# A change to a kernel

A Trainium2 kernel in raw Bass. Each change is traced through the code before it is run; then its result is given, and at the end why.

## The inputs

The reference program's inputs, by name, type and shape:

~~~text
x: float32 [6250, 256]
src: int32 [200000]
dst: int32 [200000]
L0_gnn_W: float32 [256, 256]
L0_gnn_b: float32 [256]
L0_mix_Wqkv: float32 [768, 256]
L0_mix_ln1_g: float32 [256]
L0_mix_ln1_b: float32 [256]
L0_mix_W1: float32 [256, 256]
L0_mix_b1: float32 [256]
L0_mix_W2: float32 [256, 256]
L0_mix_b2: float32 [256]
L0_mix_ln2_g: float32 [256]
L0_mix_ln2_b: float32 [256]
L0_ffn_gate_w: float32 [256, 8]
L0_ffn_gate_b: float32 [8]
L0_ffn_w1: float32 [8, 256, 1024]
L0_ffn_b1: float32 [8, 1024]
L0_ffn_w2: float32 [8, 1024, 256]
L0_ffn_b2: float32 [8, 256]
~~~

## The kernel

This version passes the check below. Parts that the changes do not touch are left out, as marked.

~~~python
from contextlib import ExitStack
import concourse.bass as bass
from concourse import mybir
ACT = mybir.ActivationFunctionType
ALU = mybir.AluOpType
AX = mybir.AxisListType
F32 = mybir.dt.float32
F32R = mybir.dt.float32r
F16 = mybir.dt.float16
I32 = mybir.dt.int32
U32 = mybir.dt.uint32
I16 = mybir.dt.int16
P = 128
D = 256
NEXP = 8
# ... lines 16 to 21 left out
PAD_SLOTS = 1 << 20
# ... lines 23 to 30 left out
class Streams:
# ... lines 32 to 45 left out
    def wait(self, eng, *tokens):
        seen = self.waited.setdefault(eng, {})
        for token in tokens:
            if token is None or seen.get(token[0], 0) >= token[1]:
                continue
            seen[token[0]] = token[1]
            self.at[eng] = max(self.at[eng], self.end.get(token, 0.0) + LAT)
            self.prog[eng].append(lambda x, s=self.sems[token[0]], v=token[1]: x.wait_ge(s, v))
    def do(self, eng, fn, *tokens, us=None):
        self.wait(eng, *tokens)
        self.prog[eng].append(fn)
        self.at[eng] += us or USUAL[eng]
    def op(self, eng, fn, *tokens, us=None):
        self.wait(eng, *tokens)
        self.count[eng] = self.count.get(eng, 0) + 1
        self.prog[eng].append(lambda x, s=self.sems[eng]: fn(x).then_inc(s, 1))
        self.at[eng] += us or USUAL[eng]
        self.end[eng, self.count[eng]] = self.at[eng]
        return eng, self.count[eng]
    def dma(self, eng, name, fn, *tokens, us=0.5):
        self.wait(eng, *tokens)
        self.count[name] = self.count.get(name, 0) + 16
        self.prog[eng].append(lambda x, s=self.sems[name]: fn(x).then_inc(s, 16))
# ... lines 69 to 72 left out
    def last(self, name):
        return (name, self.count[name]) if self.count.get(name) else None
    def play(self, eng, engine):
        for fn in self.prog[eng]:
# ... lines 77 to 83 left out
    def add(self, key, make, cond=lambda: True):
        self.items.append((key, cond, make))
# ... lines 86 to 107 left out
def interleave(S, threads, until=lambda: False):
# ... lines 109 to 114 left out
class Rounds(Streams):
# ... lines 116 to 122 left out
    def wait(self, eng, *tokens):
        seen = self.waited.setdefault(eng, {})
        for token in tokens:
            if token is None or seen.get(token[0], 0) >= token[1]:
                continue
            seen[token[0]] = token[1]
            self.prog[eng].append((None, lambda x, s=self.sems[token[0]], v=token[1]: x.wait_ge(s, v), None, 0))
    def do(self, eng, fn, *tokens):
        self.wait(eng, *tokens)
        self.prog[eng].append((self.tag, fn, None, 0))
    def signalling(self, eng, name, n, fn, tokens):
        self.wait(eng, *tokens)
        self.count[name] = self.count.get(name, 0) + n
        s = self.sems[name]
        self.prog[eng].append((self.tag, lambda x: fn(x).then_inc(s, n), s, n))
        return name, self.count[name]
    def op(self, eng, fn, *tokens):
        return self.signalling(eng, eng, 1, fn, tokens)
    def dma(self, eng, name, fn, *tokens):
        return self.signalling(eng, name, 16, fn, tokens)
    def play(self, eng, x, nc, filled, units):
        prog, cuts = self.prog[eng], self.cuts[eng]
        for tag, fn, _, _ in prog[:cuts[0]]:
            fn(x)
        filled = filled(x) if filled else None
        def emit(part, empty):
            due = []
            for tag, fn, sem, n in part:
                if tag in empty:
                    if sem is not None:
                        if due and due[-1][0] is sem:
                            due[-1][1] += n
                        else:
                            due.append([sem, n])
# ... lines 157 to 170 left out
        for part, tags in parts:
# ... lines 172 to 179 left out
def build(nc, dims, xp, eds, srcf, dstf, blast, gnn_w, gnn_b, wqkvt, ln1_g, ln1_b, w1t, b1, w2t, b2,
          ln2_g, ln2_b, gate_w, gate_b, fw1, fb1, fw2, fb2, out):
    N, E, NT, NP, RW, CAP = (dims[k] for k in ("N", "E", "NT", "NP", "RW", "CAP"))
    NCH, ND = dims["NCH"], dims["ND"]
    NBE = -(-NCH // EB)
    NPAIR = -(-NT // 2)
    NROW = P * RW
    EC = RW * ROW
    NSLOT = -(-CAP // P)
# ... lines 189 to 194 left out
    KEYS = NSLOT * NEXP
# ... lines 196 to 200 left out
    qd = nc.dram_tensor("qd", [NPAIR, P, 2, D], F32).ap()
    turns = sorted([((k + 1) / ND, 0) for k in range(ND)] + [((k + 1) / (NPAIR - ND), 1) for k in range(NPAIR - ND)])
    GD = [g for g, (_, kind) in enumerate(turns) if kind == 0]
    GG = [g for g, (_, kind) in enumerate(turns) if kind == 1]
    cuts = list(range(0, NPAIR, 11))
    if len(cuts) > 1 and NPAIR - cuts[-1] < 6:
        cuts[-1] = NPAIR - 3
    GROUPS = list(zip(cuts, cuts[1:] + [NPAIR]))
    MB = 3
    GW = 2 * max(b - a for a, b in GROUPS)
    def pair(g):
        return list(range(2 * g, min(2 * g + 2, NT)))
    def rows(ap, g):
        ts = pair(g)
# ... lines 215 to 217 left out
    DT = [t for g in GD for t in pair(g)]
    GT = [t for g in GG for t in pair(g)]
    outer = ExitStack()
    with outer:
        def sbo(name, shape, dt):
            return outer.enter_context(nc.sbuf_tensor(name, shape, dt))
        ident = sbo("ident", [P, P], F32)
        ones = sbo("ones", [P, P], F32)
        tri16 = sbo("tri16", [P, P], F16)
        ones16 = sbo("ones16", [P, P], F16)
# ... lines 228 to 235 stand in the diff
        bank = [outer.enter_context(nc.psum_tensor(f"bank{i}", [P, 512], F32)) for i in range(8)]
        names = ["sp", "pool", "act", "dve", "pe"]
        dmas = (["blast", "dst", "dst1", "src", "srcg", "w", "bc", "d16", "near", "out", "accz"]
                + [f"x{i}" for i in range(XR)] + [f"row{i}" for i in range(8)]
# ... lines 240 to 244 left out
        hand = {n: outer.enter_context(nc.semaphore(f"g_{n}"))
                for n in ("go", "col", "row", "idxp", "eq", "sum", "new", "tab", "acc", "put", "done", "join")}
        with ExitStack() as ctx:
            def sb(name, shape, dt):
                return ctx.enter_context(nc.sbuf_tensor(name, shape, dt))
# ... lines 250 to 253 left out
            adj = hw[:, :, :].rearrange("p a b -> p (a b)").bitcast(F16).rearrange("p (k r d) -> p k r d", k=2, r=NT)
            scr = max(NT * 2 * D, 13 * EC + 2 + 8 * ROW + NT * ROW)
            tbl_ = sr("tbl", [P, scr], F16)
            tbl = tbl_[:, 0:NT * 2 * D].rearrange("p (r c) -> p r c", r=NT)
            used = 0
            def scratch(n, dt):
                nonlocal used
                size = n * (2 if dt == I32 else 1)
# ... lines 262 to 272 left out
            nears = scratch(2 * (EC + ROW), F16).rearrange("p (c k j) -> p c k j", c=RW + 1, k=2)
# ... lines 274 to 279 left out
            gw = sb("gw", [P, 2, NEXP], F32)
            gbc = sb("gbc", [P, NEXP], F32)
            iota16 = sb("iota16", [P, P], F16)
            iota1 = sb("iota1", [P, P], F16)
            iotar = sb("iotar", [P, 2 * NT], F16)
            ident16 = sb("ident16", [P, P], F16)
            lower = sb("lower", [P, P], F16)
            mhalf = sb("mhalf", [P, 8], F32)
            kve = [sb(f"kve{s}", [P, 2, 132], F32R) for s in "hl"]
            flag = sb("flag", [1, 1], I32)
            start_i = sb("start_i", [P, NT + 1], I32)
# ... lines 291 to 295 left out
            deg = sb("deg", [P, NT], F32)
            rden = sb("rden", [P, 2, 2, 4], F32)
            dinv = sb("dinv", [P, NT], F32)
            dup = sb("dup", [P, NT], F32)
# ... lines 300 to 306 stand in the diff
            def wk(alloc, name, n, dt=F32):
                return [alloc(f"{name}{i}", [P, 2, D], dt) for i in range(n)]
            wraw = sa("wraw", [P, 2, 3 * D], F32)
            wgt.update({n: [sa(f"{n}{s}", [P, 2, D], F32R) for s in "hl"] for n in ("wq", "wk", "wg", "wv")})
# ... lines 311 to 316 left out
            bls = sa("bls", [P, RW], I32)
            blh = sa("blh", [P, RW], I32)
            bll = sa("bll", [P, RW], I32)
            bl2 = [sa(f"bl2{i}", [P, RW, 2], F16) for i in range(2)]
# ... lines 321 to 323 left out
            less = sa("less", [P, 7, ROW], F16)
            ptr = sa("ptr", [P, NT + 1], F32)
            bad = sa("bad", [P, 3], F32)
# ... lines 327 to 344 left out
            def dve_rsqrt(S, v, y, t, tok):
# ... lines 346 to 348 left out
                for _ in range(3):
                    tok = S.op("dve", lambda x: x.tensor_tensor(t, y, y, ALU.mult), tok, us=0.1)
                    tok = S.op("dve", lambda x: x.scalar_tensor_tensor(t, t, -0.5, v, ALU.mult, ALU.mult), tok, us=0.1)
                    tok = S.op("dve", lambda x: x.scalar_tensor_tensor(y, t, 1.5, y, ALU.add, ALU.mult), tok, us=0.1)
# ... lines 353 to 361 left out
            def matmuls(S, jobs, *tok, us=None):
                for n, (o, l, r, s, e) in enumerate(jobs):
                    fn = lambda x, o=o, l=l, r=r, s=s, e=e: x.matmul(o, l, r, start=s, stop=e)
                    if n + 1 < len(jobs):
                        S.do("pe", fn, *tok, us=us)
                    else:
                        return S.op("pe", fn, *tok, us=us)
# ... lines 369 to 378 left out
            def ramp(ap, *pattern, base=0, cm=0):
                return S.op("pool", lambda x: x.iota(ap, [list(p) for p in pattern], base=base, channel_multiplier=cm,
                                                     allow_small_or_imprecise_dtypes=True))
            fill = lambda ap, v, *tok: S.op("pool", lambda x: x.memset(ap, v), *tok)
# ... lines 383 to 394 left out
            def constants():
                yield "pool", None
                for m in ("shift", "wrap", "first"):
                    fill(cst[m][:, :], 0.0)
                fill(ident16[:, :], 0.0)
                yield "pool", None
                for m in (tri16, ones16, valid, head, lower):
                    fill(m[:, :], 1.0)
                yield "pool", None
                ramp(iota1[:, :], (1, P), base=1)
                a = ramp(iotar[:, :], (0, 2), (1, NT), base=1)
                yield "pool", a
                fill(iotar[0:64, NT:2 * NT], -1.0, a)
                fill(iotar[64:P, 0:NT], -1.0, a)
# ... lines 409 to 413 left out
                sel(tri16, ALU.is_ge, 0.0, 0, -1, [[1, P]], a)
                sel(lower, ALU.is_gt, 0.0, 0, 1, [[-1, P]], a)
                yield "pool", None
                free["valid"] = sel(valid, ALU.is_ge, 0.0, VLAST - 1, -1, [[0, 1]], a)
                a = sel(head, ALU.is_ge, 0.0, 0, 1, [[-32, 4]], a)
                yield "pool", a
                free["head"] = sel(head, ALU.is_ge, 0.0, 31, -1, [[32, 4]], a)
                fill(cst["first"][0:1, :], 1.0, a)
                fill(cst["wrap"][0:1, P - 1:P], 1.0, a)
# ... lines 423 to 437 stand in the diff
            t_bl = S.dma("sp", "blast", lambda x: x.dma_start(bls[:, :], blast.rearrange("(p c) -> p c", p=P)), us=0.1)
            load_x(0)
            t_w = S.dma("sp", "w", lambda x: x.dma_start(wraw[:, :, :], wqkvt.rearrange("(c p) o -> p c o", p=P)), us=3.0)
            for g in range(1, min(3, NPAIR)):
                load_x(g)
            t_dst = S.dma("sp", "dst", lambda x: x.dma_start(dstw, bass.AP(dstf.tensor, 0, [[EC, P], [1, EC + 1]])), us=3.0)
            for g in range(3, min(5, NPAIR)):
                load_x(g)
            t_src = S.dma("sp", "src", lambda x: x.dma_start(srcs, bass.AP(srcf.tensor, 0, [[EC, P], [1, EC + ROW]])), us=3.0)
            for g in range(5, min(XR, NPAIR)):
# ... lines 448 to 451 left out
            for i, src in enumerate((ln1_b, b2)):
                S.dma("sp", "bc", lambda x, i=i, src=src: x.dma_start(lbs[:, i, :], src.rearrange("(a n) -> a n", a=1).partition_broadcast(64)))
            for dst_, src in ((b1c[:, :], b1), (lnc[:, :, 0], ln1_g), (lnc[:, :, 1], ln1_b)):
                S.dma("sp", "bc", lambda x, dst_=dst_, src=src: x.dma_start(dst_, cols(src), allow_slow_non_contiguous=True))
            t_bc = S.dma("sp", "bc", lambda x: x.dma_start(gw[:, :, :], gate_w.rearrange("(c p) e -> p c e", p=P)))
            def onehot(S, out, k, w, ramp_, val, *tok, us=None):
                return S.op("dve", lambda x: x.tensor_tensor(
                    out.rearrange("p k (w t) -> p k w t", t=2),
                    ramp_.rearrange("p (w t) -> p w t", t=2).unsqueeze(1).to_broadcast([P, k, w // 2, 2]),
                    val.unsqueeze(2).to_broadcast([P, k, w // 2, 2]), ALU.is_equal), *tok, us=us)
            def ended():
                ohs = srcl.bitcast(F16)[:, 0:RW * P].rearrange("p (c k) -> p c k", c=RW)
# ... lines 464 to 544 left out
                free["bad"] = S.op("dve", lambda x: x.tensor_reduce(bad[:, 1:2], dstn, AX.X, ALU.max), a, us=1.8)
# ... lines 546 to 562 left out
                    free["one"] = S.op("dve", lambda x, i=i: x.tensor_copy(xtok[0][i][:, :, D], ones[:, 0:2]), a, us=0.08)
# ... lines 564 to 566 left out
            ends = {b - 1: (a, b) for a, b in groups}
# ... lines 568 to 616 left out
            def project(g):
# ... lines 618 to 620 left out
                jobs = []
# ... lines 622 to 628 left out
                jobs = []
# ... lines 630 to 636 left out
                jobs = []
# ... lines 638 to 693 left out
            def sums(g):
                jobs = []
# ... lines 696 to 766 left out
            th = {n: Thread(b) for n, b in (("sums", 0.36), ("halves", 0.23), ("keys", 0.07), ("keep", 0.11), ("queries", 0.31),
# ... lines 768 to 784 left out
            def heads():
# ... lines 786 to 796 left out
                jobs = []
# ... lines 798 to 813 left out
            for e in ("act", "sp", "pe", "pool", "dve"):
                S.wait(e, free["kv"], *[S.last(n) for n in ("dve", "act", "pool", "pe", "near", "d16", "q0", "q1", "tab")])
# ... lines 816 to 835 left out
            b2s = weight("b2s", [P, NEXP, D], F32)
            b1s = weight("b1s", [P, NEXP, HID // P], F32)
# ... lines 838 to 841 left out
            ews[1][1] = [halfw(1, s, 1) for s in range(2)]
            ews[0][1][1] = halfw(1, 1, 0)
            ews[0][0] = [halfw(0, s, 0) for s in range(2)]
            pad(XB + TB)
# ... lines 846 to 858 stand in the diff
            lst = sb("lst", [P, 2, 2, 2, ROW], F16)
            sel2 = sb("sel2", [P, 2, 2, ROW, 2], F16)
            ohs = sb("ohs", [P, 2, NB, P], F16)
            ohr = sb("ohr", [P, 2, NB, 2 * NT], F16)
            ring = sb("ring", [P, RING, 2 * D], F16)
            ohe = sb("ohe", [P, 2, EB, P], F16)
            edb = sb("edb", [P, 2, NCH, 2], I32)
            dl2 = sb("dl2", [P, 2, NCH, 2], F16)
# ... lines 867 to 895 left out
            def attend(S, g, did):
# ... lines 897 to 910 left out
                for j in range(nj):
                    jobs = []
# ... lines 913 to 937 left out
            def mixer(S, g, did):
                ts = pair(g)
                nj, n = len(ts), len(ts) * P
                wide = lambda v: bc[v][:, :].unsqueeze(1).to_broadcast([P, nj, D])
# ... lines 942 to 950 left out
                jobs = []
# ... lines 952 to 967 left out
                jobs = []
# ... lines 969 to 976 left out
                t_p = b
# ... lines 978 to 988 left out
            def closing(S, g, did, agg, key, t_agg):
# ... lines 990 to 1008 left out
                else:
                    for j, t in enumerate(ts):
# ... lines 1011 to 1019 left out
                jobs = []
                for j in range(nj):
                    jobs += [(BW[:, j * 8:(j + 1) * 8], vb[:, c2, j * P:(j + 1) * P], gw[:, c2, :], c2 == 0, c2 == 1) for c2 in range(2)]
                yield "pe", b
                b = free["vb"] = matmuls(S, jobs, b, t_bc)
                yield "dve", b
                free["BW"] = free["logits"] = S.op("dve", lambda x: x.tensor_tensor(
                    logits[:, ts[0]:ts[-1] + 1, :], BW[:, 0:nj * 8].rearrange("p (j e) -> p j e", j=nj),
                    gbc[:, :].unsqueeze(1).to_broadcast([P, nj, NEXP]), ALU.add), b, us=0.1)
            def route(S, lo, hi, bank_free, next_bank, t_ev):
                w = hi - lo
# ... lines 1031 to 1158 stand in the diff
                wants = lambda *names: [lambda n=n: over(n) for n in names]
                raw = []
                for k, n in enumerate(("w1raw", "w2raw")):
                    yield "sp", *wants(n)
                    raw.append(load_expert(S, k, 0, over(n)))
                for k in range(2):
                    for h in range(4):
# ... lines 1166 to 1169 left out
                        b = S.op("dve", lambda x, hi=hi, lo=lo, src=src: x.tensor_tensor(lo, src, hi.bitcast(F32), ALU.subtract), a,
# ... lines 1171 to 1175 left out
            def table_again(S, tok):
                used = {}
                tb = [xrb[i][:, :, :].rearrange("p a b -> p (a b)").bitcast(F16).rearrange("p (k j c) -> p k j c", k=2, j=2)
                      for i in range(2)]
                for g in range(NPAIR):
                    buf = tb[(g // 2) % 2][:, g % 2]
                    for j, t in enumerate(pair(g)):
# ... lines 1183 to 1188 left out
            def fast(S):
                t_adj, t_nb, t_sel, t_used, t_dense = {}, {}, {}, {}, {}
                t_mm, t_ev, t_oh, t_rows = {}, {}, {}, {}
# ... lines 1192 to 1195 left out
                def bank_free():
                    return t_ev.get(taken[0] - 2, False) if taken[0] >= 2 else None
                def next_bank():
                    taken[0] += 1
                    return taken[0] - 1, (MM0, MM1)[taken[0] % 2]
# ... lines 1201 to 1205 left out
                def prepare(s):
# ... lines 1207 to 1224 left out
                    k, bk = next_bank()
# ... lines 1226 to 1244 left out
                def adjacency(s):
                    t = DT[s]
                    g, j = divmod(t, 2)
                    k2 = GD.index(g)
                    half = lambda lo, hi: adj[:, k2 % 2, :, j * P:(j + 1) * P].rearrange("p r (h i) -> p i h r", h=2)[:, lo:hi]
                    for q, (lo, hi) in enumerate(batches):
                        kq = (s * nbatch + q) % 2
                        for i in range(lo, hi, KB):
                            w = min(KB, hi - i)
                            yield "pe", emitted(t_oh, (s, q)), bank_free
                            k, bk = next_bank()
                            jobs = [(bk[:, m * 2 * NT:(m + 1) * 2 * NT], ohs[:, kq, i - lo + m, :], ohr[:, kq, i - lo + m, :], True, True)
# ... lines 1257 to 1315 left out
                def chunks(g):
                    ts = pair(g)
                    for j, t in enumerate(ts):
# ... lines 1319 to 1325 left out
                    for j, t in enumerate(ts):
# ... lines 1327 to 1338 left out
                                else:
                                    S.do("pe", fn, t_ring[m, k], t_ohe[m, k // EB])
                    t_sum[g] = t_put[number[GT.index(ts[-1]), NCH - 1]]
                th = {n: Thread(b) for n, b in (("close", 0.01), ("second", 0.03), ("first", 0.01), ("sum", 0.01), ("fetch", 0.32),
                                                ("edge", -0.37), ("gather", -0.48), ("prep", 1.36), ("build", 0.04), ("mark", 0.7),
                                                ("hot", -0.02), ("load", -0.87), ("route", 0.35), ("dense", -0.04))}
                when = lambda *c: (lambda: all(k < 0 or k in th[n].done for n, k in c))
                for g in range(NPAIR):
                    th["first"].add(g, lambda g=g: attend(S, g, did), when(("second", g - 2)))
                    th["second"].add(g, lambda g=g: mixer(S, g, did), lambda g=g: ("xh", g) in did and when(("close", g - 3))())
                    if g in GD:
                        k = GD.index(g)
                        th["close"].add(g, lambda g=g, k=k: closing(S, g, did, (AG0, AG1)[k % 2], ("AG", k % 2), t_dense[k]), lambda k=k: k in t_dense)
                        th["dense"].add(k, lambda k=k: dense(k), lambda k=k: k < 2 or ("AG", GD[k - 2]) in did)
                    else:
                        n = GG.index(g)
                        th["close"].add(g, lambda g=g: closing(S, g, did, AG2, ("AG", 2), t_sum[g]), lambda g=g: g in t_sum)
                        th["sum"].add(g, lambda g=g: chunks(g), lambda n=n: n == 0 or ("AG", GG[n - 1]) in did)
                    for lo, hi in GROUPS:
                        if g + 1 == hi:
                            th["route"].add(lo, lambda lo=lo, hi=hi: route(S, pair(lo)[0], pair(hi - 1)[-1] + 1, bank_free, next_bank, t_ev),
                                            when(("close", hi - 1)))
                for q in range(len(DT)):
                    for n, fn in (("fetch", fetch), ("prep", prepare), ("hot", hots), ("build", adjacency)):
                        th[n].add(q, lambda fn=fn, q=q: fn(q))
                for m in range(len(GT)):
                    th["edge"].add(m, lambda m=m: edges(m))
                    th["mark"].add(m, lambda m=m: marks(m))
                th["gather"].add(0, gathers)
# ... lines 1368 to 1375 left out
                th["load"].add(0, lambda: first_expert(S, over))
                interleave(S, list(th.values()))
            def general(S):
# ... lines 1379 to 1383 left out
                for g in range(NPAIR):
                    t_z = S.dma("sp", "accz", lambda x, g=g: x.dma_start(rows(acc, g), z[:, 0:len(pair(g)), 0:D]), a)
                t_src = S.dma("sp", "src", lambda x: x.dma_start(srcs, bass.AP(srcf.tensor, 0, [[EC, P], [1, EC + ROW]])))
                t_dst = S.dma("sp", "dst", lambda x: x.dma_start(dstw, bass.AP(dstf.tensor, 0, [[EC, P], [1, EC + 1]])))
                S.wait("dve", t_src, t_dst)
                S.op("dve", lambda x: x.tensor_scalar(lo7, dsts, 127, None, ALU.bitwise_and))
                a = S.op("dve", lambda x: x.tensor_scalar(hi7, dsts, 7, None, ALU.arith_shift_right))
                S.wait("dve", a)
# ... lines 1392 to 1396 left out
                def deg_dve(x):
                    with x.Fori(0, EC) as i:
# ... lines 1399 to 1401 left out
                        x.tensor_copy(hcol[:, 0:1], hi7[:, bass.ds(i, 1)]).then_inc(hand["col"], 1)
                        x.wait_ge(hand["col"], 1)
                        x.sem_clear(hand["col"])
                        x.tensor_scalar(o1, iota16[:, :], dcol[:, 0:1], None, ALU.is_equal)
                        x.tensor_scalar(o2, iota16[:, :], hcol[:, 0:1], None, ALU.is_equal).then_inc(hand["eq"], 1)
# ... lines 1407 to 1418 left out
                S.wait("dve", t_z)
                drain(norms(S, ncol, a))
                t_tab = table_again(S, S.last("dve"))
                S.wait("pool", t_z, *t_tab)
                S.wait("dve", *t_tab)
                S.wait("pe", S.last("dve"))
                wide = xnb[:, 0, 0:P]
# ... lines 1426 to 1433 left out
                S.wait("pool", a)
                S.wait("dve", a)
# ... lines 1436 to 1442 left out
                def agg_dve(x):
                    with x.Fori(0, EC) as i:
# ... lines 1445 to 1447 left out
                        x.tensor_copy(wide, dc.to_broadcast([P, P])).then_inc(hand["col"], 1)
# ... lines 1449 to 1460 left out
                def agg_pe(x):
                    with x.Fori(0, EC) as i:
                        take(x, "col")
                        x.matmul(bank[6][:, 0:P], wide, ident[:, :], start=True, stop=True).then_inc(hand["sum"], 1)
# ... lines 1465 to 1467 left out
                def agg_pool(x):
                    x.sem_inc(hand["go"], 1)
                    with x.Fori(0, EC) as i:
                        take(x, "idxp")
                        x.indirect_dma_start(rowt, None, tab, bass.IndirectOffsetOnAxis(ap=srcc.bitcast(U32), axis=0)).then_inc(hand["tab"], 16)
                        x.indirect_dma_start(accb, None, acc, bass.IndirectOffsetOnAxis(ap=di, axis=0),
                                             bounds_check=NP - 1, oob_is_err=False).then_inc(hand["acc"], 16)
                        take(x, "put")
                        x.indirect_dma_start(acc, bass.IndirectOffsetOnAxis(ap=di, axis=0), new, None,
                                             bounds_check=NP - 1, oob_is_err=False).then_inc(hand["done"], 16)
# ... lines 1478 to 1483 left out
                S.wait("dve", t_acc)
                S.wait("pe", t_acc)
                did = {}
                used = {}
                for g in range(NPAIR):
# ... lines 1489 to 1498 left out
                    for lo, hi in GROUPS:
                        if g + 1 == hi:
                            drain(route(S, pair(lo)[0], pair(hi - 1)[-1] + 1, lambda: None, lambda: (0, MM0), {}))
                drain(first_expert(S, lambda name: used[NPAIR - 1]))
# ... lines 1503 to 1509 left out
            for s in (F, G):
                s.wait("sp", *[s.last(f"xr{i}") for i in range(2)], *[s.last(f"tw{i}") for i in range(3)], s.last("accz"),
# ... lines 1512 to 1522 left out
def experts(nc, dims, lead, join, bank, ident, token, mprob, used_units, xr, ewr, ews, b1s, b2s, fw1, fw2, out):
    N, NT, CAP = dims["N"], dims["NT"], dims["CAP"]
    NSLOT = -(-CAP // P)
    KEYS = NSLOT * NEXP
    HC = HID // P
    RB, OB = 12, 3
    AHEAD = 3
    NU = -(-NSLOT // 2)
    UNITS = [(e, u) for e in range(NEXP) for u in range(NU)]
    blocks = lambda u: [b for b in (2 * u, 2 * u + 1) if b < NSLOT]
    with ExitStack() as ctx:
        def sb(name, shape, dt):
            return ctx.enter_context(nc.sbuf_tensor(name, shape, dt))
# ... lines 1536 to 1538 left out
        S = Rounds(sems)
# ... lines 1540 to 1543 left out
        y1 = sb("y1", [P, 2, D], F32)
        sm = sb("sm", [P, 2, D], F32)
        fin = sb("fin", [P, 2, D], I32)
        ng = sb("ng", [P, 2, D], F32)
        obuf = sb("obuf", [P, OB, 2, D], F32)
        dv = lambda fn, *tok: S.op("dve", fn, *(tok or (S.last("dve"),)))
        for e in S.prog:
            S.do(e, lambda x: x.wait_ge(join, 5))
        t_fill = S.op("pool", lambda x: x.memset(obuf[:, :, :, :].rearrange("p a b c -> p (a b c)"), 0.0))
        S.wait("dve", t_fill)
        toks = lambda key: token[:, key:key + 1]
        S.cut()
        t_rb, t_xs, t_ws, t_raw, t_out, t_ob, t_h, t_y, t_used, free = ({} for _ in range(10))
        slot = lambda i: (2 * i) % RB
        def fetch(i):
            e, u = UNITS[i]
            for j, b in enumerate(blocks(u)):
                k = slot(i) + j
                t_rb[i, j] = S.dma("pool", f"rb{k}", lambda x, k=k, key=e * NSLOT + b: x.indirect_dma_start(
                    rbuf[:, k, :], None, xr, bass.IndirectOffsetOnAxis(ap=toks(key), axis=0)),
                    t_out.get(i - RB // 2))
        def tokens(i):
            n = len(blocks(UNITS[i][1]))
            tp = bank[i % 2]
            jobs = [(tp[:, c * D + j * P:c * D + (j + 1) * P], rbuf[:, slot(i) + j, c * P:(c + 1) * P]) for j in range(n) for c in range(2)]
            S.wait("pe", free.get(("tp", i % 2)), *[t_rb[i, j] for j in range(n)])
            for o, s in jobs[:-1]:
                S.do("pe", lambda x, o=o, s=s: x.transpose(o, s, ident[:, :]))
            a = S.op("pe", lambda x: x.transpose(jobs[-1][0], jobs[-1][1], ident[:, :]))
# ... lines 1573 to 1575 left out
            t_xs[i] = free["tp", i % 2] = S.op("dve", lambda x: x.tensor_tensor(xl, tv, xh.bitcast(F32), ALU.subtract), a, free.get(("xs", i % 2)))
        def products(todo, *tok):
            S.wait("pe", *tok)
# ... lines 1579 to 1582 left out
        def hidden(i, q):
# ... lines 1584 to 1590 left out
            t_m = products(todo, t_xs[i], t_ws.get((e, 0)), free.get(("h", q)))
# ... lines 1592 to 1613 left out
        def results(i):
# ... lines 1615 to 1618 left out
            yv, sv, fv, gv, o, x2 = y1[:, 0:n, :], sm[:, 0:n, :], fin[:, 0:n, :], ng[:, 0:n, :], obuf[:, i % OB, 0:n, :], rbuf[:, slot(i):slot(i) + n, D:2 * D]
# ... lines 1620 to 1647 left out
        nothing = lambda: iter(())
# ... lines 1649 to 1680 left out
        S.wait("sp", *[S.last(f"ob{i}") for i in range(2 * OB)])
# ... lines 1682 to 1729 left out
~~~

## The check

Each version is built for the chip and then run in the instruction-level simulator with its race detector on. The run must end, and the outputs must be finite and agree with the reference within bounds. A version can fail by a data race, a semaphore race, a deadlock, NaN or inf, wrong values, a read of memory that it has not written, or a refusal by the build. The simulator fills memory that was never written with NaN and refuses most reads of bytes that still belong to an earlier tile.

## Change 1, to the kernel above

~~~diff
--- before.py
+++ after.py
@@ -228,8 +228,8 @@
         valid = sbo("valid", [P, 1], F32)
         logits = sbo("logits", [P, NT, NEXP], F32)
         base = sbo("base", [P, NEXP], F32)
-        mtok = sbo("mtok", [P, KEYS], F32)
-        mprob = sbo("mprob", [P, KEYS], F32)
+        meta = sbo("meta", [P, 2, KEYS], F32)
+        mprob, mtok = meta[:, 0, :], meta[:, 1, :]
         token = sbo("token", [P, KEYS], U32)
         used_units = sbo("units", [1, NEXP], I32)
         cnt = sbo("cnt", [1, NEXP], F32)
@@ -300,7 +300,8 @@
             ddn = sb("ddn", [P, NT], F32)
             ncol = [sb(f"ncol{i}", [P, NT], F32) for i in range(2)]
             order = sb("order", [P, NEXP], F32)
-            tokv = sb("tokv", [P, NT, 2, 2], F16)
+            tokf = sb("tokf", [P, NT], F32)
+            limit = sb("limit", [P, NEXP], F32)
             ctxa = ExitStack()
             def sa(name, shape, dt):
                 return ctxa.enter_context(nc.sbuf_tensor(name, shape, dt))
@@ -423,15 +424,15 @@
                 free["const"] = fill(ptr[:, NT:NT + 1], float(E))
                 yield "pool", None
                 ramp(order[:, :], (-1, NEXP), base=NEXP)
-                ramp(tokv[:, :, 0, :], (P, NT), (0, 2), base=-P * (NT - 1))
-                ramp(tokv[:, :, 1, :], (0, 2 * NT), base=1 - P, cm=1)
-                fill(base[:, :], 0.0)
+                ramp(tokf[:, :], (P, NT), base=1 - NP, cm=1)
+                ramp(base[:, :], (NSLOT * P, NEXP))
+                ramp(limit[:, :], (NSLOT * P, NEXP), base=CAP)
                 a = fill(pick[:, :], 0.0)
                 a = fill(pick[0:1, :], 1.0, a)
                 free["pick"] = fill(pick[32:33, :], 1.0, a)
                 S.wait("pool", free["pick"])
-                fill(mtok[:, :], float(NP - 1))
-                fill(mprob[:, :], 0.0)
+                fill(mtok, float(NP - 1))
+                fill(mprob, 0.0)
             t_x = {}
             def load_x(g, *tok):
                 t_x[g] = S.dma("sp", f"x{g % XR}", lambda x: x.dma_start(xbuf[:, g % XR, 0:len(pair(g)), :], rows(xp, g)), *tok, us=1.0)
@@ -846,13 +847,12 @@
             hot = sb("hot", [P, GW, NEXP], F32)
             hot16 = sb("hot16", [P, GW, NEXP], F16)
             offs = sb("offs", [P, GW, NEXP], F32)
-            col = {n: sb(f"c_{n}", [P, GW], F32) for n in ("a", "b", "c", "d", "pos", "bad", "lo", "hi")}
-            posi = [sb(f"posi{i}", [P, GW], I32) for i in range(3)]
-            vals = sb("vals", [P, GW, 5, 2], F16)
-            code = [sb(f"code{i}", [P, GW, 2], F16) for i in range(2)]
-            mlo = sb("mlo", [P, MB, P], F16)
-            mhi = sb("mhi", [P, MB, KEYS], F16)
-            mrhs = sb("mrhs", [P, MB, 5, KEYS], F16)
+            col = {n: sb(f"c_{n}", [P, GW], F32) for n in ("a", "b")}
+            posi = sb("posi", [P, 3, GW], I32)
+            codes = sb("codes", [P, 2, GW], F32)
+            t_code, taken_codes = {}, [0]
+            mlo = sb("mlo", [P, MB, P], F32)
+            mhi = sb("mhi", [P, MB, 2, KEYS], F32)
             nbr = sb("nbr", [P, 3, 2, 2, ROW], F16)
             msk = sb("msk", [P, 2, 2, ROW], F16)
             mrg = sb("mrg", [P, 2, 2, ROW], F16)
@@ -1031,128 +1031,83 @@
                 lg = logits[:, lo:hi, :]
                 ht, of, h16 = hot[:, 0:w, :], offs[:, 0:w, :], hot16[:, 0:w, :]
                 c = {n: v[:, 0:w] for n, v in col.items()}
-                pi = [v[:, 0:w] for v in posi]
+                slot, part, code = posi[:, 0, 0:w], posi[:, 1:3, 0:w], codes[:, :, 0:w]
                 wide = lambda v: v.unsqueeze(2).to_broadcast([P, w, NEXP])
+                every = lambda v: v[:, :].unsqueeze(1).to_broadcast([P, w, NEXP])
                 fl = lambda v: v.rearrange("p a b -> p (a b)")
                 n = w * NEXP
-                last = [free["logits"]]
-                def dv(fn, *tok):
-                    last[0] = S.op("dve", fn, *(tok or last), us=0.15)
-                    return last[0]
-                yield "dve", *last
-                dv(lambda x: x.tensor_reduce(c["a"], lg, AX.X, ALU.max), *last, free.get("route"))
-                yield "dve", *last
-                a = dv(lambda x: x.tensor_tensor(lg, lg, wide(c["a"]), ALU.subtract))
-                yield "act", a
-                a = S.op("act", lambda x: x.activation(lg, lg, ACT.Exp), a, us=1.5)
-                yield "dve", a
-                dv(lambda x: x.tensor_reduce(c["b"], lg, AX.X, ALU.add), a)
-                yield "dve", *last
-                dv(lambda x: x.reciprocal(c["b"], c["b"]))
-                yield "dve", *last
-                dv(lambda x: x.tensor_tensor(lg, lg, wide(c["b"]), ALU.mult))
-                yield "dve", *last
-                dv(lambda x: x.tensor_reduce(c["a"], lg, AX.X, ALU.max))
-                yield "dve", *last
-                dv(lambda x: x.tensor_tensor(ht, lg, wide(c["a"]), ALU.is_equal))
-                yield "dve", *last
-                dv(lambda x: x.tensor_tensor(ht, ht, order[:, :].unsqueeze(1).to_broadcast([P, w, NEXP]), ALU.mult))
-                yield "dve", *last
-                dv(lambda x: x.tensor_reduce(c["b"], ht, AX.X, ALU.max))
-                yield "dve", *last
-                dv(lambda x: x.tensor_tensor(ht, ht, wide(c["b"]), ALU.is_equal))
+                us = 0.06 + n / 900
+                dv = lambda fn, *tok, us=us: S.op("dve", fn, *tok, us=us)
+                yield "dve", free["logits"], free.get("route")
+                t_m = dv(lambda x: x.tensor_reduce(c["a"], lg, AX.X, ALU.max), free["logits"], free.get("route"))
+                yield "dve", t_m
+                a = dv(lambda x: x.tensor_tensor(ht, lg, wide(c["a"]), ALU.is_equal), t_m)
+                t_s = dv(lambda x: x.tensor_tensor(lg, lg, wide(c["a"]), ALU.subtract), t_m)
+                yield "dve", a
+                a = dv(lambda x: x.tensor_tensor(ht, ht, every(order), ALU.mult), a)
+                yield "dve", a
+                a = dv(lambda x: x.tensor_reduce(c["b"], ht, AX.X, ALU.max), a)
+                yield "dve", a
+                a = dv(lambda x: x.tensor_tensor(h16, ht, wide(c["b"]), ALU.is_equal), a)
                 if hi == NT:
-                    yield "dve", *last
-                    dv(lambda x: x.tensor_scalar(hot[:, w - 1, :], hot[:, w - 1, :], valid[:, 0:1], None, ALU.mult))
-                yield "dve", *last
-                a = dv(lambda x: x.tensor_copy(h16, ht))
+                    yield "dve", a
+                    a = dv(lambda x: x.tensor_scalar(hot16[:, w - 1, :], hot16[:, w - 1, :], valid[:, 0:1], None, ALU.mult), a, us=0.08)
+                yield "act", t_s
+                t_e = S.op("act", lambda x: x.activation(lg, lg, ACT.Exp), t_s, us=1.5)
                 yield "pe", a, bank_free
                 k, bk = next_bank()
-                a = matmuls(S, [(bk[:, 0:n], tri16[:, :], fl(h16), True, True), (bk[:, D:D + n], ones16[:, :], fl(h16), True, True)],
-                            a, t_ev.get(k - 2))
-                sv, vb_ = vals[:, 0:w], lambda v: v.unsqueeze(2).to_broadcast([P, w, 2])
-                one = lambda i: sv[:, :, i, 0]
-                S.op("dve", lambda x: x.tensor_copy(sv[:, :, 0, :], vb_(c["a"])), free.get("places"), us=0.08)
-                S.op("dve", lambda x: x.tensor_copy(sv[:, :, 3:5, :], tokv[:, lo:hi]), us=0.08)
-                b = S.last("dve")
-                S.op("dve", lambda x: x.scalar_tensor_tensor(c["c"], one(0), -1.0, c["a"], ALU.mult, ALU.add), b, us=0.08)
-                b = S.last("dve")
-                S.op("dve", lambda x: x.tensor_scalar(sv[:, :, 1, :], vb_(c["c"]), 2.0 ** 14, None, ALU.mult), b, us=0.08)
-                b = S.last("dve")
-                S.op("dve", lambda x: x.scalar_tensor_tensor(c["d"], c["c"], 2.0 ** 14, one(1), ALU.mult, ALU.subtract), b, us=0.08)
-                b = S.last("dve")
-                S.op("dve", lambda x: x.tensor_scalar(sv[:, :, 2, :], vb_(c["d"]), 2.0 ** 10, None, ALU.mult), b, us=0.08)
-                yield "dve", a
-                bv = [bk[:, i * D:i * D + n].rearrange("p (t e) -> p t e", e=NEXP) for i in range(2)]
-                for e in range(NEXP):
-                    dv(lambda x, e=e: x.tensor_tensor_scan(of[:, :, e], ones[:, 0:w], bv[1][:, :, e], 0.0, ALU.mult, ALU.add), a)
-                yield "dve", *last
-                dv(lambda x: x.tensor_copy(lg, of))
-                a = dv(lambda x: x.tensor_tensor(of, of, bv[1], ALU.subtract), *last)
-                yield "dve", *last
-                t_ev[k] = dv(lambda x: x.tensor_tensor(of, of, bv[0], ALU.add))
-                yield "dve", *last
-                dv(lambda x: x.tensor_tensor(of, of, base[:, :].unsqueeze(1).to_broadcast([P, w, NEXP]), ALU.add))
-                yield "dve", *last
-                dv(lambda x: x.tensor_tensor(base[:, :], base[:, :], lg[:, w - 1, :], ALU.add))
-                dv(lambda x: x.tensor_tensor(of, of, ht, ALU.mult), None)
-                yield "dve", *last
-                dv(lambda x: x.tensor_reduce(c["pos"], of, AX.X, ALU.add))
-                yield "dve", *last
-                dv(lambda x: x.tensor_scalar(c["pos"], c["pos"], -1.0, None, ALU.add))
-                yield "dve", *last
-                dv(lambda x: x.tensor_scalar(c["bad"], c["pos"], float(CAP), None, ALU.is_ge))
-                dv(lambda x: x.tensor_scalar(c["lo"], c["pos"], 0.0, None, ALU.is_lt), None)
-                yield "dve", *last
-                dv(lambda x: x.tensor_scalar(c["pos"], c["pos"], 0.0, None, ALU.max))
-                yield "dve", *last
-                dv(lambda x: x.tensor_copy(pi[0], c["pos"]))
-                dv(lambda x: x.tensor_tensor(c["bad"], c["bad"], c["lo"], ALU.add), None)
-                yield "dve", *last
-                dv(lambda x: x.tensor_scalar(pi[1], pi[0], 127, None, ALU.bitwise_and))
-                dv(lambda x: x.tensor_scalar(pi[2], pi[0], 7, None, ALU.arith_shift_right), None)
-                yield "dve", *last
-                dv(lambda x: x.tensor_copy(c["lo"], pi[1]))
-                dv(lambda x: x.tensor_copy(c["hi"], pi[2]), None)
-                dv(lambda x: x.tensor_scalar(c["b"], c["b"], float(-NSLOT), float(NSLOT * NEXP), ALU.mult, ALU.add), None)
-                yield "dve", *last
-                dv(lambda x: x.tensor_tensor(c["hi"], c["hi"], c["b"], ALU.add))
-                dv(lambda x: x.scalar_tensor_tensor(c["lo"], c["bad"], -float(PAD_SLOTS), c["lo"], ALU.mult, ALU.add), None)
-                yield "dve", *last
-                dv(lambda x: x.tensor_scalar(code[0][:, 0:w], vb_(c["lo"]), -1.0, None, ALU.max))
-                dv(lambda x: x.tensor_copy(code[1][:, 0:w], vb_(c["hi"])), None)
-                free["route"] = last[0]
+                jobs = [(bk[:, (i + 1) * NEXP:n + NEXP].rearrange("p (a b) -> p a b", b=NEXP), ones16[:, :],
+                         hot16[:, i, :].unsqueeze(1).to_broadcast([P, w - i, NEXP]), i == 0, False) for i in range(w)]
+                jobs.append((bk[:, 0:NEXP], tri16[:, :], hot16[:, 0, :], False, w == 1))
+                if w > 1:
+                    jobs.append((bk[:, NEXP:n], tri16[:, :], fl(hot16[:, 1:w, :]), False, True))
+                t_p = matmuls(S, jobs, a, t_ev.get(k - 2), us=0.05)
+                yield "dve", t_p
+                a = dv(lambda x: x.tensor_tensor(of, bk[:, 0:n].rearrange("p (t e) -> p t e", e=NEXP), every(base), ALU.add), t_p)
+                yield "dve", a
+                t_ev[k] = dv(lambda x: x.tensor_tensor(base[:, :], base[:, :], bk[:, n:n + NEXP], ALU.add), t_p, a, us=0.08)
+                b = dv(lambda x: x.tensor_tensor(ht, of, every(limit), ALU.is_le), a)
+                a = dv(lambda x: x.tensor_tensor(of, of, h16, ALU.mult), b)
+                yield "dve", a
+                a = dv(lambda x: x.tensor_tensor(of, of, ht, ALU.mult), a)
+                yield "dve", a
+                a = dv(lambda x: x.tensor_reduce(c["b"], of, AX.X, ALU.add), a)
+                yield "dve", a
+                a = dv(lambda x: x.tensor_scalar(slot, c["b"], -1.0, None, ALU.add), a, us=0.08)
+                yield "dve", a
+                dv(lambda x: x.tensor_scalar(part[:, 0], slot, 127, None, ALU.bitwise_and), a, us=0.08)
+                a = dv(lambda x: x.tensor_scalar(part[:, 1], slot, 7, None, ALU.arith_shift_right), a, us=0.08)
+                yield "dve", t_e
+                b = dv(lambda x: x.tensor_reduce(c["a"], lg, AX.X, ALU.add), t_e)
+                yield "dve", a
+                a = dv(lambda x: x.tensor_copy(code, part), a, us=0.08)
+                yield "dve", b
+                b = dv(lambda x: x.reciprocal(c["a"], c["a"]), b, us=0.1)
                 yield "pe", bank_free
                 k, bk = next_bank()
-                S.wait("pe", t_ev.get(k - 2))
-                for i in range(0, w, MB):
-                    m = min(MB, w - i)
-                    yield "dve", *last, free.get("places")
-                    a = onehot(S, mhi[:, 0:m], m, KEYS, iota16[:, 0:KEYS], code[1][:, i:i + m], *last, free.get("places"), us=0.17)
-                    onehot(S, mlo[:, 0:m], m, P, iota16[:, :], code[0][:, i:i + m], *last, us=0.27)
+                last = None
+                for i in range(w):
+                    m = i % MB
+                    t = t_code.get(taken_codes[0] - MB)
+                    yield "dve", a, b, t
+                    S.op("dve", lambda x, i=i, m=m: x.tensor_scalar(mlo[:, m, :], iota16[:, :], codes[:, 0, i:i + 1], None, ALU.is_equal), a, b, t, us=0.13)
+                    for v, f in enumerate((col["a"][:, i:i + 1], tokf[:, lo + i:lo + i + 1])):
+                        last = S.op("dve", lambda x, i=i, m=m, v=v, f=f: x.tensor_scalar(
+                            mhi[:, m, v, :], iota16[:, 0:KEYS], codes[:, 1, i:i + 1], f, ALU.is_equal, ALU.mult), us=0.1)
+                    yield "pe", last
+                    t_code[taken_codes[0]] = last = S.op("pe", lambda x, i=i, m=m: x.matmul(
+                        bk[:, 0:2 * KEYS], mlo[:, m, :], fl(mhi[:, m, :, :]), start=i == 0, stop=i + 1 == w), last, t_ev.get(k - 2) if i == 0 else None, us=0.22)
+                    taken_codes[0] += 1
+                yield "dve", last
+                a = free["route"] = t_ev[k] = dv(lambda x: x.tensor_tensor(fl(meta[:, :, :]), fl(meta[:, :, :]), bk[:, 0:2 * KEYS], ALU.add), last, us=0.2)
+                if hi == NT:
                     yield "dve", a
-                    for n in range(m):
-                        a = S.op("dve", lambda x, n=n, i=i: x.tensor_tensor(
-                            mrhs[:, n].rearrange("p v (q t) -> p v q t", t=2),
-                            mhi[:, n, :].rearrange("p (q t) -> p q t", t=2).unsqueeze(1).to_broadcast([P, 5, KEYS // 2, 2]),
-                            vals[:, i + n].unsqueeze(2).to_broadcast([P, 5, KEYS // 2, 2]), ALU.mult), a, us=0.24)
-                    yield "pe", a
-                    a = free["places"] = matmuls(S, [(bk[:, 0:5 * KEYS], mlo[:, n, :], mrhs[:, n].rearrange("p v q -> p (v q)"), i + n == 0, i + n + 1 == w)
-                                                     for n in range(m)], a)
-                pv = bk[:, 0:5 * KEYS].rearrange("p (v q) -> p v q", v=5)
-                last[0] = a
-                for v, scale, dst_ in ((0, 1.0, mprob), (3, 1.0, mtok), (1, 2.0 ** -14, mprob), (4, 1.0, mtok), (2, 2.0 ** -24, mprob)):
-                    yield "dve", *last
-                    dv(lambda x, v=v, scale=scale, dst_=dst_: x.scalar_tensor_tensor(dst_[:, :], pv[:, v, :], scale, dst_[:, :], ALU.mult, ALU.add))
-                t_ev[k] = last[0]
-                if hi == NT:
-                    yield "dve", *last
-                    dv(lambda x: x.tensor_copy(token[:, :], mtok[:, :]))
-                    dv(lambda x: x.tensor_scalar(cnt[:, :], base[0:1, :], 2.0 * P - 1, None, ALU.add), None)
-                    yield "dve", *last
-                    dv(lambda x: x.tensor_copy(used_units[:, :], cnt[:, :]))
-                    yield "dve", *last
-                    dv(lambda x: x.tensor_scalar(used_units[:, :], used_units[:, :], 8, None, ALU.arith_shift_right))
+                    dv(lambda x: x.tensor_copy(token[:, :], mtok), a)
+                    a = dv(lambda x: x.tensor_tensor(cnt[:, :], base[0:1, :], limit[0:1, :], ALU.subtract), a, us=0.08)
+                    yield "dve", a
+                    a = dv(lambda x: x.tensor_scalar(used_units[:, :], cnt[:, :], float(CAP + 2 * P - 1), None, ALU.add), a, us=0.08)
+                    yield "dve", a
+                    dv(lambda x: x.tensor_scalar(used_units[:, :], used_units[:, :], 8, None, ALU.arith_shift_right), a, us=0.08)
             def load_expert(S, k, e, *tok):
                 return S.dma("sp", f"ew{k + 1}", lambda x: x.dma_start(ewr[k][:, :, :], (fw1, fw2)[k][e].rearrange("(c p) f -> p c f", p=P)), *tok, us=4.5)
             def first_expert(S, over):
~~~

### Trace

1. The diff, hunk by hunk.
- `mtok`, `mprob` become halves of `meta` [P, 2, KEYS].
- `tokv` becomes `tokf` [P, NT] F32, and `limit` [P, NEXP] is added.
- The constants: `base` now ramps by NSLOT\*P per expert, `limit` adds CAP, and `tokf` starts at 1 - NP.
- Scratch: `col` keeps "a" and "b"; `posi` and `codes` are merged; `mlo`, `mhi` become F32; `vals`, `mrhs` go; `t_code`, `taken_codes` are new.
- `route` is rewritten: a prefix group in one bank `bk` (columns 0..n+8), then a second bank for the code products (2\*KEYS columns).

2. Constants. The old pair summed to P\*t - P\*(NT-1) + p + 1 - P, which is the token minus (P\*NT - 1). `ramp(tokf[:, :], (P, NT), base=1 - NP, cm=1)` gives the same for NP = P\*NT. `tokf`, `base` and `limit` are written by Pool long before `S.wait(e, free["kv"], *[S.last(n) for n in ("dve", "act", "pool", ...` holds every engine. The fills of `meta` are Pool work covered there too.

3. Space. `meta` equals the two old tensors. `mlo` grows by 768 B and `mhi` by 18\*KEYS B, while `mrhs` frees 30\*KEYS B and `vals` goes as well. No growth of note.

4. Softmax. `t_m` writes `c["a"]`; the `is_equal` reads `lg`; `t_s` then writes `lg` in place, waiting only for `t_m`. Can the write overtake the read? Both are on VectorE, whose queue the Trainium skill's PSUM page gives as strict FIFO; its VectorE warning about missing waits concerns a read after a write, and here the read is the older one. How the detector treats this pair is not shown, so nothing rests on it. Exp waits `t_s`; the maximum becomes 1, so the reciprocal of the sum is the top probability.

5. Prefix group, w = 22, n = 176. Job i = 0 writes columns 8..184 with start; i = 1 writes 16..184; i = 21 writes 176..184. Then `tri16` goes to columns 0..8 with start False, and to 8..176. Does 0..8 add onto stale data? The skill's PSUM page says the first start clears the bits over the whole 2 KiB bank on the written quadrants, so columns 0..8 are overwritten. Block j holds the totals of earlier tiles plus its own inclusive prefix; block 22 holds the group total. The layout is right.

6. Slot arithmetic. `of` is NSLOT\*P\*e plus a one-based place; `is_le` against `limit` keeps places up to CAP. Dropped or invalid rows give c["b"] = 0, slot -1, low part 127, high part -1, which matches no column of `iota16[:, 0:KEYS]`. Unit counts: base - limit + CAP + 2P - 1 equals count + 2P - 1, as before. Correct, provided `of` gets the right PSUM columns.

7. Code loop. Trip i = 0 uses slot 0, i = 3 reuses slot 0 and waits `t_code[taken - 3]`, the matmul of trip 0; i = 21 uses slot 0 and waits trip 18. A new group restarts m at 0 while `taken_codes` goes on, but its first operation waits `free["route"]`, issued after the last code matmul. The two `mhi` writes carry no token, yet follow the `mlo` operation's waits on the same engine. Half 0 of `mhi` carries the probability and half 1 the token, matching `meta`.

8. When do the lambdas read their names? `op` does `self.prog[eng].append(lambda x, s=self.sems[eng]: fn(x).then_inc(s, 1))`, and `play` calls them later: `for fn in self.prog[eng]:`. Any name not bound as a default is looked up then. In the new route:
`a = dv(lambda x: x.tensor_tensor(of, bk[:, 0:n].rearrange(...), every(base), ALU.add), t_p)`
`t_ev[k] = dv(lambda x: x.tensor_tensor(base[:, :], base[:, :], bk[:, n:n + NEXP], ALU.add), ...)`
Later the same generator runs `k, bk = next_bank()` again. Which bank is read? The second one. The removed code built `bv` eagerly from the first `bk`, and `bv` was never rebound. The prefix matmuls stay right, because `jobs` holds sliced views and `matmuls` binds them by default arguments. `n` and `w` are no longer rebound, so they are harmless.

9. Can the second bank be the first? `return taken[0] - 1, (MM0, MM1)[taken[0] % 2]` alternates. With first number k, the second is k+1+c, where c counts banks taken by other threads in between. Odd c gives the same bank; even c the other one. In `general`, `lambda: (0, MM0)` always returns the same bank, so only `fast` is hit.

10. Last group. It starts after ("close", hi-1); `close` is sequential, and a dense close needs its `t_dense`, so the printed takers `prepare` and `adjacency` should be finished. Then c = 0: `of` and `base` take the other bank's leftover contents. The second group's first matmul waits on later DVE work, so this case is not itself a race, but slots and unit counts come out as garbage.

11. Earlier groups, for example pairs 0..10 when NPAIR exceeds 11. About ten DVE steps, each with a `yield`, separate the two calls, while `adjacency` goes on taking banks with `yield "pe", emitted(t_oh, (s, q)), bank_free`. With c = 2, k+1 is an adjacency product in the other bank. Its matmul is gated by `t_oh` and by the evacuation of k-1; none of the printed waits names the route's `of` read, since `t_ev[k-1]` was recorded for the bank's proper reader. The DVE read is gated only by `t_p`, and PE may write k+1 right after `t_p`. So PE writes and DVE reads one bank with nothing between them. A one-hot prepared later on DVE could order them by chance.

12. Remaining places. `experts` slices `mprob`, which works on a view. Fp32 matmul operands already occur with `gw`. Between the route's two bank calls only DVE, ACT and PE work is needed, so no slot cycle appears.

13. Weighing. The late-bound `bk` is a sure fault: the last group reads the wrong bank, and bad values follow at the end of the run. With several groups, an even c of two or more in an earlier group also leaves the DVE read unordered with an adjacency matmul in that bank, and this would be reported before any output is compared. The interleaving is not printed in full, so the race is likely rather than certain; wrong values are the second candidate. The forecast is failure, a data race on the PSUM bank first.

Verdict before the run: it fails with a data race (chance of passing: 4 in 100).

### Result

The version failed with a data race.

~~~text
PsumBankConflict: PSUM bank conflict (core 0): DVE READ(bank0) and the earlier Activation READ(bank0) both use PSUM bank 0, partitions 0-31, and nothing orders them: the earlier instruction is Activation instruction #782 and engine DVE is only synchronized with Activation instructions through #781.
Prior Instruction I-6857 : ACT Activation wait:S[s_pe]>=1152 out=[dt.float16@hw_set+173:[[25088, 128], [1, 5], [64, 2], [256, 49]]] in=[dt.float32@bank0_set:[[512, 128], [1, 490]], 0, 1, 0] func=ActivationFunctionType.Copy  update:S[s_act]++1
Current Instruction I-13880 : DVE TensorTensor wait:S[s_pe]>=1157 out=[dt.float32@offs_set:[[176, 128], [1, 176]]] in=[dt.float32@bank0_set:[[512, 128], [1, 176]], dt.float32@base_set:[[8, 128], [0, 22], [1, 8]]] op=AluOpType.add  update:S[s_dve]++1
~~~

## Trying a fix

Steps 8 and 11: I-13880, the 176-column `of` add after `t_p`, reads rebound `bk`, bank0, unordered with I-6857, ACT #782's 490-column adjacency read; DVE knows #781. Bind the first `bk` in both adds. `t_code` also likely carries `fast` tokens into `general`; it becomes local to `route`.

~~~diff
--- before.py
+++ after.py
@@ -851,5 +851,4 @@
             posi = sb("posi", [P, 3, GW], I32)
             codes = sb("codes", [P, 2, GW], F32)
-            t_code, taken_codes = {}, [0]
             mlo = sb("mlo", [P, MB, P], F32)
             mhi = sb("mhi", [P, MB, 2, KEYS], F32)
@@ -1064,7 +1063,7 @@
                 t_p = matmuls(S, jobs, a, t_ev.get(k - 2), us=0.05)
                 yield "dve", t_p
-                a = dv(lambda x: x.tensor_tensor(of, bk[:, 0:n].rearrange("p (t e) -> p t e", e=NEXP), every(base), ALU.add), t_p)
-                yield "dve", a
-                t_ev[k] = dv(lambda x: x.tensor_tensor(base[:, :], base[:, :], bk[:, n:n + NEXP], ALU.add), t_p, a, us=0.08)
+                a = dv(lambda x, bk=bk: x.tensor_tensor(of, bk[:, 0:n].rearrange("p (t e) -> p t e", e=NEXP), every(base), ALU.add), t_p)
+                yield "dve", a
+                t_ev[k] = dv(lambda x, bk=bk: x.tensor_tensor(base[:, :], base[:, :], bk[:, n:n + NEXP], ALU.add), t_p, a, us=0.08)
                 b = dv(lambda x: x.tensor_tensor(ht, of, every(limit), ALU.is_le), a)
                 a = dv(lambda x: x.tensor_tensor(of, of, h16, ALU.mult), b)
@@ -1086,5 +1085,5 @@
                 yield "pe", bank_free
                 k, bk = next_bank()
-                last = None
+                last, t_code, taken_codes = None, {}, [0]
                 for i in range(w):
                     m = i % MB
~~~

Both adds now read the bank their prefix matmuls wrote. `t_p` follows the PE wait for that bank's previous evacuation, so the earlier ACT or DVE access is ordered too, and `t_ev[k]` releases the right bank. The later code matmuls and `meta` add use the final `bk`, as they should. A local `t_code` still guards every slot reuse inside a group. The remaining risk is a hidden second fault, such as the in-place subtraction into `lg` or the prefix accumulation layout. Chance of passing: 85 in 100.

The patched version passed the check.

The pass confirms that binding the first `bk` in both adds cures the reported conflict and hides no further failure in this check; the patched version was not run on a chip. No order is added there, and the change is kept whole. The two `t_code` hunks rest on a guess at left-out lines, marked likely, and no run tested them alone. Within a group the slot waits stay; a new group's first DVE operation waits `free["route"]`.

## Why change 1 failed

The rule is on the Trainium skill's PSUM page: two engines on one bank and quadrant collide, reads against reads included. The prefix matmuls wait `t_ev.get(k - 2)`, which covers the right bank's last reader and not the last reader of the other bank.

Before the change `bv` was a list built ahead of the second take, so it kept its bank. A chip is harmed: the wrong bank gives wrong slots whatever the timing, and a collision is possible (not run).

The trace in hindsight. Step 8 decided it: the late lookup of `bk` against the eager `bv`.

Step 11 took "PE writes and DVE reads one bank" as the pair; the reported pair is an earlier ACT read and the DVE read.
Step 13's "an even c of two or more" is too narrow: the ACT read waits for a count below the prefix group's, so no take in between is needed and c = 0 suffices.
Step 10's "so this case is not itself a race" weighed only the later matmul and left out the previous reader of that bank; for the last group no run shows either way.

The result settles that an earlier group meets the race: 176 columns is w = 22, while the count 49 in the ACT output gives NT = 49, so the last group is pairs 22..24 with w = 5. Wrong values from the wrong bank were never reached in the failing run; the patched version passes the comparison. Steps 10 and 11 leaned on unprinted scheduling.

To carry over. When a change moves slices of a bank into lambdas that run later, check whether the bank's name is rebound in the same function. If it is, look at the wrong bank's earlier readers on other engines as well as its later writers.
